# A change to a kernel

A Trainium2 kernel in raw Bass. Each change is traced through the code before it is run; then its result is given, and at the end why.

## The inputs

From the reference program:

~~~python
kernel_name = 'mk_recurrent_d2_jaxref_r4_c12e85'
~~~

The reference program's inputs, by name, type and shape:

~~~text
L0_attn_x: float32 [8, 512, 256]
L0_attn_Wq: float32 [256, 256]
L0_attn_Wk: float32 [256, 256]
L0_attn_Wv: float32 [256, 256]
L0_attn_norm_w: float32 [8, 32]
L0_attn_Wo: float32 [256, 256]
L0_attn_bo: float32 [256]
L0_attn_diff_weight: float32 []
L0_ffn_w_route: float32 [8, 256]
L0_ffn_compress: float32 [16, 256]
L0_ffn_routed: float32 [8, 256, 16]
L1_attn_W_in: float32 [3072, 256]
L1_attn_b_in: float32 [3072]
L1_attn_k_dist_emb: float32 [11, 64]
L1_attn_v_dist_emb: float32 [11, 64]
L1_attn_W_out: float32 [256, 1024]
L1_attn_b_out: float32 [256]
L1_ffn_theta: float32 [256, 256]
L1_ffn_phi: float32 [256, 256]
L1_ffn_theta_noise: float32 [256, 256]
L1_ffn_phi_noise: float32 [256, 256]
~~~

## The kernel

This version passes the check below. Parts that the changes do not touch are left out, as marked.

~~~python
from contextlib import ExitStack
import numpy as np
import concourse.bass as bass
from concourse import mybir
F32 = mybir.dt.float32
F32R = mybir.dt.float32r
I32 = mybir.dt.int32
ALU = mybir.AluOpType
ACT = mybir.ActivationFunctionType
X = mybir.AxisListType.X
P = 128
B, S, E = 8, 512, 256
KC = E // P
QT = S // P
# ... lines 15 to 18 left out
HG = 4
HALF = 4
UNITS = 16
NE, R = 8, 16
WCAT = E + NE + R
# ... lines 24 to 26 left out
PAIRS = 2
SUMS = PAIRS * HALF
# ... lines 29 to 32 left out
LAG = 2
SCALE0 = float(F0) ** -0.5
EPS32 = float(np.finfo(np.float32).eps)
H1 = 16
D1 = 64
HP = H1 // 2
NREL = 8
NS = 64
NT1 = S // NS
TOK = NS * B
TT = TOK // P
BLK = 32
# ... lines 45 to 51 left out
def stand_alone(eng, passed):
    eng.sem_inc(passed, 1)
def over_batches(eng, body, before=1, after=1):
# ... lines 55 to 77 left out
def layer0_jobs(b):
# ... lines 79 to 81 left out
    for slot, (kind, shift, k) in zip(SLOTS, JOBS):
# ... lines 83 to 85 left out
        jobs.append((slot, kind, HALF * b + shift if by_half else b + shift, k))
# ... lines 87 to 94 stand in the diff
ROOM = 16384
class Shared:
    def __init__(self, nc, ctx):
        def sb(name, shape, dt=F32):
            return ctx.enter_context(nc.sbuf_tensor(name, shape, dt))
        def rooms(*shapes):
            parts, at = [], 0
            for shape in shapes:
                size = int(np.prod(shape))
                part = room[:, at:at + size]
                names = "abc"[:len(shape)]
                if len(shape) > 1:
                    part = part.rearrange(f"p ({' '.join(names)}) -> p {' '.join(names)}",
                                          **{n: d for n, d in zip(names[:-1], shape[:-1])})
                parts.append(part)
# ... lines 110 to 119 stand in the diff
        self.kdb = self.ot[:, 6, 0:HP * 2 * NREL].rearrange("p (h c) -> p h c", h=HP)
# ... lines 121 to 168 stand in the diff
            return ctx.enter_context(nc.sbuf_tensor(name, shape, dt))
        def bank(name):
            return ctx.enter_context(nc.psum_tensor(name, [P, 512], F32))
        def sem(name):
            return ctx.enter_context(nc.semaphore(name))
# ... lines 174 to 183 left out
        pick = sb("pick", [P, HALF, BLK])
        mhalf = sb("mhalf", [P, QT])
        xb, xn = shared.xb, shared.xn
        stat, mv = sb("stat", [P, QT, 6]), sb("mv", [P, QT, 2])
        veps, rstd = sb("veps", [P, QT]), sb("rstd", [P, QT])
        negm, nmr = sb("negm", [P, QT]), sb("nmr", [P, QT])
# ... lines 190 to 197 stand in the diff
        mh, ml = sb("mh", [HG * QT, P], F32R), sb("ml", [HG * QT, P], F32R)
        probs = shared.probs
        sums = shared.sums
        wqk = sums[:, 0, 0:2, :].rearrange("p a (k n) -> p a k n", k=HALF)
        at = shared.at
# ... lines 203 to 206 left out
        ot = sb("ot", [P, KC, S])
# ... lines 208 to 210 left out
        th, sg = sb("th", [P, QT, E]), sb("sg", [P, 2, QT, E])
        s_, g_ = sg[:, 0, :, :], sg[:, 1, :, :]
        an = sg[:, :, :, :].rearrange("p a b (s h e) -> p (a b s) h e", s=2, h=HG).rearrange(
            "p (t s) h e -> p t s h e", t=QT)
        xr, x1o = sb("xr", [P, QT, E]), sb("x1o", [P, 2, E])
# ... lines 216 to 218 left out
        d_bank = bank("d_bank")
        misc = bank("misc0")
        first_banks = (a_bank, d_bank, misc, t_bank[0], t_bank[1])
        last_banks = (misc, s_bank[0], s_bank[1], s_bank[2], t_bank[0], t_bank[1])
# ... lines 223 to 225 left out
        m.w_load = sem("w_load0")
        m.wsplit = sem("wsplit0")
        m.x_load = sem("x_load0")
# ... lines 229 to 235 left out
        m.xt_psum = sem("xt_psum0")
        m.xt_high = sem("xt_high0")
        m.xt_low = sem("xt_low0")
# ... lines 239 to 254 left out
        m.exp_done = sem("exp_done0")
        m.a_done = sem("a_done0")
        m.d_done = sem("d_done0")
        m.a_evac = sem("a_evac0")
        m.d_evac = sem("d_evac0")
        m.td_psum = sem("td_psum0")
        m.recip_ok = sem("recip_ok0")
        m.ta_psum = sem("ta_psum0")
        m.an_ok = sem("an_ok0")
        m.o_ok = sem("o_ok0")
        m.ss_ok = sem("ss_ok0")
        m.ms_ok = sem("ms_ok0")
        m.rms_ok = sem("rms_ok0")
        m.ot_psum = sem("ot_psum0")
        m.ot_evac = sem("ot_evac0")
        m.prod_ok = sem("prod_ok0")
        m.ones = sem("ones0")
# ... lines 272 to 279 left out
        m.zt_evac = sem("zt_evac0")
# ... lines 281 to 283 left out
        m.wf_gate = sem("wf_gate0")
# ... lines 285 to 302 stand in the diff
# ... lines 303 to 305 left out
        def _(sp):
# ... lines 307 to 338 left out
            def load_x(b):
                wait(sp, m.xn_ok, QT * b)
                stand_alone(sp, m.sp_passed)
                sp.dma_start(xb[:, :, :], io["x"][b].rearrange("(t p) c -> p t c", p=P)).then_inc(m.x_load, 16)
            def load_residual(b):
                wait(sp, m.x1_ok, QT * b)
                stand_alone(sp, m.sp_passed)
                sp.dma_start(xr[:, :, :], io["x"][b].rearrange("(t p) c -> p t c", p=P)).then_inc(m.xr_load, 16)
# ... lines 347 to 353 stand in the diff
                park_parts(i)
                if i == 2:
# ... lines 356 to 365 stand in the diff
                            if not (isinstance(b, int) and b >= B - 2):
# ... lines 367 to 388 left out
# ... lines 389 to 402 stand in the diff
            def job(kind, i, k, bank):
# ... lines 404 to 432 left out
                if kind == "TA":
                    pe.wait_ge(m.a_evac, HALF * (i + 1))
                    for hf in range(HALF):
# ... lines 436 to 442 stand in the diff
                if kind == "ZT":
# ... lines 444 to 470 left out
            def value_step(b, hf, c):
                y = HALF * b + hf
                hg = hf // 2
                if c == 0:
                    wait(pe, m.a_evac, y)
                if hf == 0:
                    pe.wait_ge(m.v_ok, QT * b + c + 1)
                pe.wait_ge(m.exp_done, UNITS * y + 4 * c + 4)
                for h in range(HG):
                    mm = pe.matmul(a_bank[BLK * h:BLK * h + BLK, :],
# ... lines 481 to 488 stand in the diff
                for h in range(HG):
                    mm = pe.matmul(d_bank[BLK * h:BLK * h + BLK, :], pick[:, hf, :], sums[:, pair, h, :],
                                   start=first, stop=last)
                mm.then_inc(m.d_done, 1)
            prev = None
            def side(kind, i, k):
                nonlocal prev
                wait(pe, *drained(*prev))
                job(kind, i, k, misc)
                prev = (kind, i, 0 if kind in ("PROJ", "M") else k)
# ... lines 499 to 519 left out
            def body(b):
# ... lines 521 to 526 left out
                for hf in range(HALF):
                    for w in range(UNITS):
# ... lines 529 to 533 left out
                        if w % 4 == 3:
                            step = 4 * hf + w // 4 - LAG
                            if step >= 0:
# ... lines 537 to 542 stand in the diff
                                denominators(b, hf - 1, pair)
                            elif not (isinstance(b, int) and b < 1):
                                denominators(b - 1, HALF - 1, pair)
                        for (jh, jw), kind, i, k in jobs:
# ... lines 547 to 562 stand in the diff
                job(kind, i, k, last_banks[n % len(last_banks)])
        @block.scalar
        def _(act):
# ... lines 566 to 575 left out
            def side(kind, i, k, bank=misc):
# ... lines 577 to 592 left out
                if kind == "M":
                    act.wait_ge(m.m_psum, i + 1)
                    wait(act, m.m_placed, 16 * MROWS * i)
                    act.activation(mh[:, :], bank[0:HG * QT, 0:P], ACT.Copy).then_inc(m.m_high, 1)
                if kind == "DEV":
                    act.wait_ge(m.d_done, SUMS * (i + 1))
# ... lines 599 to 605 stand in the diff
                    act.activation(th[:, k, :], o[:, k, :], ACT.Square, accum_out=ss[:, k:k + 1]).then_inc(m.ss_ok, 1)
                if kind == "OT":
                    act.wait_ge(m.ot_psum, KC * i + k + 1)
# ... lines 609 to 627 left out
            def values_out(y, hf):
                act.wait_ge(m.a_done, 4 * (y + 1))
                if hf % 2:
                    act.activation(at[:, hf, :], a_bank[:, :], ACT.Copy, scale=neg_dw[:, 0:1]).then_inc(m.a_evac, 1)
                else:
                    act.activation(at[:, hf, :], a_bank[:, :], ACT.Copy).then_inc(m.a_evac, 1)
            normalise(0, range(QT))
            for n, (kind, i, k) in enumerate(FIRST_JOBS):
                side(kind, i, k, first_banks[n % len(first_banks)])
            act.wait_ge(m.fold, 5)
            def body(b):
                first = isinstance(b, int) and b < 1
                jobs = layer0_jobs(b)
                for hf in range(HALF):
                    for w in range(UNITS):
# ... lines 643 to 654 left out
                        for (jh, jw), kind, i, k in jobs:
                            if (jh, jw) == (hf, w):
                                side(kind, i, k)
# ... lines 658 to 673 stand in the diff
                    dve.bn_stats(stat[:, t, :], xb[:, t, :]).then_inc(m.stats, 1)
# ... lines 675 to 789 left out
            def body(b):
# ... lines 791 to 793 left out
                for hf in range(HALF):
                    for w in range(UNITS):
# ... lines 796 to 798 left out
                        if not (isinstance(b, int) and b >= B - 2):
                            for n in range(2):
                                if (hf, w) == STATS[n]:
# ... lines 802 to 818 stand in the diff
# ... lines 819 to 828 left out
            def add_pair(b, hf, pair):
                pool.wait_ge(m.exp_done, UNITS * (HALF * b + hf) + 8 * (pair + 1))
                wait(pool, m.d_done, SUMS * b + PAIRS * hf + pair - 1)
                for h in range(HG):
                    add = pool.tensor_tensor(sums[:, pair, h, :], probs[:, 2 * pair, h, :], probs[:, 2 * pair + 1, h, :],
                                             ALU.add)
                add.then_inc(m.sum_ok, 1)
            def add_maps(b):
                pool.wait_ge(m.an_ok, QT * (b + 1))
                wait(pool, m.ot_psum, KC * b)
                wait(pool, m.ss_ok, QT * b)
# ... lines 840 to 845 stand in the diff
                pool.tensor_tensor(z[:, :, :, :], gt[:, 6, :, :].unsqueeze(3).to_broadcast([P, QT, NE, R]),
                                   lc[:, :, NE:NE + R].unsqueeze(2).to_broadcast([P, QT, NE, R]),
                                   ALU.mult).then_inc(m.z_ok, 1)
# ... lines 849 to 876 left out
            def body(b):
# ... lines 878 to 894 left out
                add_pair(b, 2, 1)
# ... lines 896 to 910 stand in the diff
def layer1_steps():
    steps = [("V", k) for k in range(2 * TT)] + [("Q", 0), ("K", 0)]
    for hp in range(HP):
# ... lines 914 to 923 left out
def layer1(nc, io, shared, x1_dram, out):
    with ExitStack() as ctx:
        def sb(name, shape, dt=F32):
            return ctx.enter_context(nc.sbuf_tensor(name, shape, dt))
        def banks(name, n=1):
# ... lines 929 to 948 stand in the diff
        xt_h, xt_l = sb("xt_h1", [P, KC, TOK], F32R), sb("xt_l1", [P, KC, TOK], F32R)
        qt, kt = sb("qt", [P, 2, TOK]), shared.kt
# ... lines 951 to 954 left out
        ot = shared.ot
# ... lines 956 to 959 left out
# ... lines 960 to 988 stand in the diff
        m.rstd_ok = sem("rstd_ok1")
        m.xn_ok = sem("xn_ok1")
        m.xt_psum = sem("xt_psum1")
        m.xt_high = sem("xt_high1")
        m.xt_low = sem("xt_low1")
# ... lines 994 to 998 left out
        m.v_psum = sem("v_psum1")
        m.v_ok = sem("v_ok1")
# ... lines 1001 to 1036 left out
        m.pe_passed = sem("pe_passed1")
        m.stored = (m.stored_even, m.stored_odd)
# ... lines 1039 to 1042 left out
                    "PD": (m.pdt_ok, i + 1)}[kind]
# ... lines 1044 to 1050 stand in the diff
            def rows(i):
                return x1_dram.rearrange("n s c -> (n s) c").rearrange("(i t p) c -> i p t c", t=TT, p=P)[i]
            def load_x(i):
# ... lines 1054 to 1069 stand in the diff
                    stand_alone(sp, m.sp_passed)
                    sp.dma_start(o_rows[i, W_ORDER[t]], so[:, t % 2, :]).then_inc(m.stored[t % 2], 16)
# ... lines 1072 to 1075 left out
        def _(pe):
# ... lines 1077 to 1087 left out
            def transposes(i, kc, bank=misc):
                pe.wait_ge(m.xn_ok, i + 1)
                if bank is misc:
                    misc_free()
                for t in range(TT):
                    mm = pe.transpose(bank[:, t * P:(t + 1) * P], xn[:, t, kc * P:(kc + 1) * P], ident[:, :])
                mm.then_inc(m.xt_psum, 1)
                if bank is misc:
                    prev_misc[0] = ("XT", i, kc)
            def free_pr(i, kind, k):
                n = through_pr.index((kind, k))
                if n >= 2:
                    wait(pe, *drained(through_pr[n - 2][0], i, through_pr[n - 2][1]))
# ... lines 1101 to 1120 stand in the diff
                last = isinstance(i, int) and i >= NT1 - 1
# ... lines 1122 to 1129 left out
                mm.then_inc(m.r_psum, 1)
                prev_misc[0] = ("R", i, 0)
# ... lines 1132 to 1142 stand in the diff
# ... lines 1143 to 1207 left out
                              start=False, stop=True).then_inc(m.w_psum, 1)
# ... lines 1209 to 1224 stand in the diff
                    wait(act, m.qk_psum, 2 * HP * i)
# ... lines 1226 to 1228 left out
                act.activation(xt[:, kc, :], bank[:, :], ACT.Copy)
# ... lines 1230 to 1239 stand in the diff
                act.activation(ex[:, k % 2, :, :, :], sc[:, k % 2, :, :, :], ACT.Exp, scale=D1 ** -0.5).then_inc(m.ex_ok, 1)
            def body(i):
# ... lines 1242 to 1248 stand in the diff
                        if k == 0:
                            wait(act, m.o_psum, HP * i)
                        c = 512 * (k % 2)
                        act.activation(v[:, k // 2, c:c + 512], pr[:, through_pr.index(("V", k)) % 2, :],
# ... lines 1253 to 1258 stand in the diff
                        bank = pr[:, through_pr.index((kind, k)) % 2, :]
                        act.activation((qt, kt)[side][:, k % 2, :], bank, ACT.Identity,
                                       bias=bqkv[:, HP * side + k:HP * side + k + 1]).then_inc(m.qk_ok, 1)
# ... lines 1262 to 1285 left out
                act.activation(pdt[:, :], misc[:, :], ACT.Copy).then_inc(m.pdt_ok, 1)
            over_batches(act, body)
# ... lines 1288 to 1294 stand in the diff
                    dve.bn_stats(stat[:, t, :], xb[:, t, :]).then_inc(m.stats, 1)
                dve.wait_ge(m.stats, TT * (i + 1))
                wait(dve, m.veps_ok, i)
                stand_alone(dve, m.dve_passed)
                for t in range(TT):
                    dve.bn_aggr(mv[:, t, :], stat[:, t, :]).then_inc(m.aggr, 1)
# ... lines 1301 to 1394 left out
            def gate_output(i, n):
                t = W_ORDER[n]
                dve.wait_ge(m.so_ok, TT * i + n + 1)
                dve.scalar_tensor_tensor(so[:, n % 2, :], so[:, n % 2, :], 0.5, q2[:, t, :], op0=ALU.mult,
                                         op1=ALU.mult).then_inc(m.sg_ok, 1)
                dve.wait_ge(m.sg_ok, TT * i + n + 1)
# ... lines 1401 to 1424 stand in the diff
                last = isinstance(i, int) and i >= NT1 - 1
# ... lines 1426 to 1460 left out
        def _(pool):
# ... lines 1462 to 1468 stand in the diff
# ... lines 1469 to 1478 left out
            def weigh(i, k):
                pool.wait_ge(m.rc_ok, HP * i + k + 1)
                pool.tensor_tensor(ex[:, k % 2, :, :, :], ex[:, k % 2, :, :, :],
# ... lines 1482 to 1488 stand in the diff
# ... lines 1489 to 1516 left out
    kdx = np.zeros((2, D1, 2, NREL), np.float32)
    vdx = np.zeros((2, D1, HP, H1, NREL), np.float32)
    for h in range(2):
        kdx[h, :, h, :] = kd.T
        for hp in range(HP):
# ... lines 1522 to 1542 left out
    pick = np.zeros((P, HALF, BLK), np.float32)
# ... lines 1544 to 1562 left out
        shared = Shared(nc, ctx)
# ... lines 1564 to 1570 left out
    arrays, io = {}, []
# ... lines 1572 to 1580 left out
~~~

## The check

Each version is built for the chip and then run in the instruction-level simulator with its race detector on. The run must end, and the outputs must be finite and agree with the reference within bounds. A version can fail by a data race, a semaphore race, a deadlock, NaN or inf, wrong values, a read of memory that it has not written, or a refusal by the build. The simulator fills memory that was never written with NaN and refuses most reads of bytes that still belong to an earlier tile. The race detector takes semaphore waits and drains, with what follows from them, as order. Queue order serves between TensorE's matmuls and transposes, except in the row-tile case below; on another engine it does not order a compute instruction's write after an earlier compute instruction's read, whatever the distance. It also counts as data races, when nothing orders them, two engines on one PSUM bank and 32-partition quadrant, reads included; two matmuls from different row tiles of one tiling mode into one bank and quadrant; and two Pool instructions in which different Q7 cores both read or both write the same 16 partitions, the cores being counted from each operand's start partition. A wait on an engine's compute instruction covers its earlier compute instructions. Most reads of SBUF or PSUM bytes last written under another tensor's name are refused, padding included.

## Change 1, to the kernel above

~~~diff
--- before.py
+++ after.py
@@ -87,8 +87,11 @@
     return jobs
 FIRST_JOBS = [("XT", 0, 0), ("XT", 0, 1), ("PROJ", 0, 0), ("PROJ", 1, 0), ("V", 0, 0), ("V", 0, 1),
               ("PROJ", 2, 0), ("M", 0, 0)]
-LAST_JOBS = [("TD", B - 1, 0)] + [("TA", B - 1, t) for t in range(QT)] + [("OT", B - 1, 0), ("OT", B - 1, 1),
-             ("ZT", B - 1, 0)] + [("WF", B - 1, t) for t in range(QT)]
+LAST_JOBS = [("ZT", B - 1, 0), ("TA", B - 1, 0), ("TA", B - 1, 1), ("TD", B - 1, 0), ("TA", B - 1, 2), ("TA", B - 1, 3),
+             ("OT", B - 1, 0), ("OT", B - 1, 1)] + [("WF", B - 1, t) for t in range(QT)]
+TRIG = tuple((1, w) for w in (0, 1, 2, 3, 4, 8, 9, 10)) + tuple((2, w) for w in (0, 1, 2, 3, 8, 9, 10))
+WIN_PIECES = 8
+WIN_BATCHES = (1, B - 2)
 TWO_PI = (6.28125, 0.0019350051879882812, 3.019916050561733e-07)
 ROUND = 1.5 * 2.0 ** 23
 PI_BELOW = 3.1415925
@@ -110,10 +113,15 @@
                 at += size
             assert at == ROOM
             return parts
+        room_at = -(-nc.sbuf_base // 32) * 32
         room = sb("room", [P, ROOM])
+        sb("stacks", [P, 2 * HALF * HG // 2 * S])
+        assert nc.sbuf_base == room_at + 4 * (ROOM + 2 * HALF * HG // 2 * S)
+        def at(name, shape, dt, offset):
+            return nc.alloc_sbuf_tensor_at(name, shape, dt, offset=offset)[(slice(None),) * len(shape)]
         self.probs, self.sums, self.at, self.xb, self.xn = rooms(
             (4, HG, S), (2, HG, S), (HALF, S), (QT, E), (QT, E))
-        self.work, self.ot, self.q2, self.th, self.wout, self.sq, self.kt = rooms(
+        self.low, self.ot, self.q2, self.th, self.wout, self.sq, self.kt = rooms(
             (KC * 3 * H1 * D1,), (HP, TOK), (TT, E), (TT, E), (HP, E), (2, 2 * E), (2, TOK))
         self.wqn = self.ot[:, 0:4, :].rearrange("p a b -> p (a b)").rearrange("p (h c) -> p h c", h=HP)
         self.vdx = self.ot[:, 4:6, :].rearrange("p a b -> p (a b)").rearrange("p (h c) -> p h c", h=HP)
@@ -121,48 +129,84 @@
         self.ones = self.ot[:, 7, 0:P]
         halves = [part[:, i, :].rearrange("p (k n) -> p k n", k=KC) for part in (self.sq, self.kt) for i in range(2)]
         self.ang, self.turns = halves[0::2], halves[1::2]
-        self.noise = (self.q2[:, 0:KC, :], self.th[:, 0:KC, :])
         self.ident = sb("ident", [P, P])
         self.bqkv = sb("bqkv", [P, 3 * HP])
         self.apart = sb("apart", [P, BLK])
         self.own = sb("own", [P, NREL])
         self.kdx = sb("kdx", [P, 2, NREL])
+        self.win = sb("win", [P, KC, 3 * H1 * D1])
+        self.work = self.win[:, :, :].rearrange("p k n -> p (k n)")
+        wide = KC * 3 * H1 * D1
+        stacks_at = room_at + 4 * ROOM
+        self.qst = at("qst", [P, HALF, HG // 2, S], F32R, stacks_at)
+        self.kst = at("kst", [P, HALF, HG // 2, S], F32R, stacks_at + 4 * HALF * HG // 2 * S)
+        self.win_l = at("win_l", [P, KC, 3 * H1 * D1], F32R, room_at)
+        self.win_h = at("win_h", [P, KC, 3 * H1 * D1], F32R, stacks_at)
+        self.cs_h = at("cs_h", [P, KC, 2 * E], F32R, stacks_at + 4 * wide)
+        self.xb1 = at("xb1", [P, TT, E], F32, stacks_at + 4 * (wide + 2 * KC * E))
+        self.gk = sb("gk", [P, KC, H1, NREL])
+        self.halfpi = sb("halfpi", [P, 1])
+        self.consts = ctx.enter_context(nc.semaphore("consts1"))
+        self.w_high = ctx.enter_context(nc.semaphore("w_high1"))
+        self.w_low = ctx.enter_context(nc.semaphore("w_low1"))
+        self.g_psum = ctx.enter_context(nc.semaphore("g_psum1"))
+        self.g_ok = ctx.enter_context(nc.semaphore("g_ok1"))
+        self.sin_ok = ctx.enter_context(nc.semaphore("sin_ok1"))
+        self.cs_high = ctx.enter_context(nc.semaphore("cs_high1"))
+        self.x_load = ctx.enter_context(nc.semaphore("x_load1"))
+        self.x1_stored_even = ctx.enter_context(nc.semaphore("x1_stored_even"))
+        self.x1_stored_odd = ctx.enter_context(nc.semaphore("x1_stored_odd"))
+        self.x1_stored_first = ctx.enter_context(nc.semaphore("x1_stored_first"))
+        self.k_load = ctx.enter_context(nc.semaphore("k_load1"))
         self.w_load = ctx.enter_context(nc.semaphore("w_load1"))
         self.b_load = ctx.enter_context(nc.semaphore("b_load1"))
         self.theta_load = ctx.enter_context(nc.semaphore("theta_load1"))
         self.trig = ctx.enter_context(nc.semaphore("trig1"))
-    B_LOADS, THETA_LOADS = 8, 4
+    B_LOADS, K_LOADS, THETA_LOADS = 3, 4, 4
+    def load_weights(self, sp, io, n):
+        cols = slice(n * 3 * H1 * D1 // WIN_PIECES, (n + 1) * 3 * H1 * D1 // WIN_PIECES)
+        sp.dma_start(self.win[:, :, cols],
+                     io["win"].rearrange("(k p) n -> p k n", p=P)[:, :, cols]).then_inc(self.w_load, 16)
+    def load_angles(self, sp, io):
+        for dst, name in ((self.ang[0], "theta"), (self.turns[0], "theta_noise"), (self.ang[1], "phi"),
+                          (self.turns[1], "phi_noise")):
+            sp.dma_start(dst, io[name].rearrange("(k p) n -> p k n", p=P)).then_inc(self.theta_load, 16)
+        for dst, src in ((self.kdx[:, :, :], io["kdx"]), (self.bqkv[:, :], io["bqkv"]),
+                         (self.apart[:, :], io["apart"]), (self.own[:, :], io["own"])):
+            sp.dma_start(dst, src).then_inc(self.k_load, 16)
     def load_first(self, sp, io):
-        for dst, name in ((self.ang[0], "theta"), (self.noise[0], "theta_noise"), (self.ang[1], "phi"),
-                          (self.noise[1], "phi_noise")):
-            sp.dma_start(dst, io[name].rearrange("(k p) n -> p k n", p=P)).then_inc(self.theta_load, 16)
-        sp.dma_start(self.work.rearrange("p (k n) -> p k n", k=KC),
-                     io["win"].rearrange("(k p) n -> p k n", p=P)).then_inc(self.w_load, 16)
-        for dst, src in (
-                (self.wqn, io["wqn"].rearrange("(h p) c -> p h c", p=P)), (self.vdx, io["vdx"]),
-                (self.kdx[:, :, :], io["kdx"]), (self.bqkv[:, :], io["bqkv"]), (self.apart[:, :], io["apart"]),
-                (self.own[:, :], io["own"]), (self.ones, io["ones"])):
-            sp.dma_start(dst, src).then_inc(self.b_load, 16)
+        sp.dma_start(self.wqn, io["wqn"].rearrange("(h p) c -> p h c", p=P)).then_inc(self.b_load, 16)
     def load_last(self, sp, io):
-        sp.dma_start(self.wout, io["wout"].rearrange("(h p) c -> p h c", p=P)).then_inc(self.b_load, 16)
-    def less_turns(self, dve, a):
+        for dst, src in ((self.ones, io["ones"]), (self.vdx, io["vdx"]),
+                         (self.wout, io["wout"].rearrange("(h p) c -> p h c", p=P))):
+            sp.dma_start(dst, src).then_inc(self.k_load, 16)
+    def load_tokens(self, sp, x1_dram):
+        sp.dma_start(self.xb1, x1_dram.rearrange("n s c -> (n s) c").rearrange("(i t p) c -> i p t c", t=TT, p=P)[0]
+                     ).then_inc(self.x_load, 16)
+    def less_turns(self, dve, step):
+        a, op = step // 8, step % 8
         ang, turns = self.ang[a], self.turns[a]
-        if a == 0:
+        if step == 0:
             dve.wait_ge(self.theta_load, 16 * self.THETA_LOADS)
-        n = 8 * a
-        dve.tensor_tensor(ang, ang, self.noise[a], ALU.add).then_inc(self.trig, 1)
-        dve.wait_ge(self.trig, n + 1)
-        dve.tensor_scalar(turns, ang, float(1 / (2 * np.pi)), ROUND, ALU.mult, ALU.add).then_inc(self.trig, 1)
-        dve.wait_ge(self.trig, n + 2)
-        dve.tensor_scalar(turns, turns, ROUND, None, ALU.subtract).then_inc(self.trig, 1)
-        dve.wait_ge(self.trig, n + 3)
-        for i, c in enumerate(TWO_PI):
-            dve.scalar_tensor_tensor(ang, turns, -c, ang, op0=ALU.mult, op1=ALU.add).then_inc(self.trig, 1)
-            dve.wait_ge(self.trig, n + 4 + i)
-        dve.tensor_scalar(ang, ang, PI_BELOW, -PI_BELOW, ALU.min, ALU.max).then_inc(self.trig, 1)
-        if a == 0:
-            dve.wait_ge(self.trig, n + 7)
+        elif op:
+            dve.wait_ge(self.trig, step)
+        if op == 0:
+            dve.tensor_tensor(ang, ang, turns, ALU.add).then_inc(self.trig, 1)
+        if op == 1:
+            dve.tensor_scalar(turns, ang, float(1 / (2 * np.pi)), ROUND, ALU.mult, ALU.add).then_inc(self.trig, 1)
+        if op == 2:
+            dve.tensor_scalar(turns, turns, ROUND, None, ALU.subtract).then_inc(self.trig, 1)
+        if 3 <= op < 6:
+            dve.scalar_tensor_tensor(ang, turns, -TWO_PI[op - 3], ang, op0=ALU.mult, op1=ALU.add).then_inc(self.trig, 1)
+        if op == 6:
+            dve.tensor_scalar(ang, ang, PI_BELOW, -PI_BELOW, ALU.min, ALU.max).then_inc(self.trig, 1)
+        if op == 7:
             dve.scalar_tensor_tensor(turns, ang, -1.0, ang, op0=ALU.mult, op1=ALU.max).then_inc(self.trig, 1)
+    def low_weights(self, dve, n, part):
+        dve.wait_ge(self.w_high, n + 1)
+        cols = slice(part * H1 * D1, (part + 1) * H1 * D1)
+        dve.tensor_tensor(self.win_l[:, :, cols], self.win[:, :, cols],
+                          self.win_h[:, :, cols].bitcast(F32), ALU.subtract).then_inc(self.w_low, 1)
 def layer0(nc, io, io1, shared, x1_dram):
     with ExitStack() as ctx:
         def sb(name, shape, dt=F32):
@@ -190,8 +234,8 @@
         xt = sb("xt", [P, KC, S])
         xt_h, xt_l = sb("xt_h", [P, KC, S], F32R), sb("xt_l", [P, KC, S], F32R)
         qk_h, qk_l = sb("qk_h", [P, S], F32R), sb("qk_l", [P, S], F32R)
-        qst = [sb(f"qst{i}", [P, HG // 2, S], F32R) for i in range(HALF)]
-        kst = [sb(f"kst{i}", [P, HG // 2, S], F32R) for i in range(HALF)]
+        qst = [shared.qst[:, i, :, :] for i in range(HALF)]
+        kst = [shared.kst[:, i, :, :] for i in range(HALF)]
         v = sb("v", [P, QT, E])
         lc = sb("lc", [P, QT, NE + R])
         negmax = sb("negmax", [P, 2, HG, QT])
@@ -285,18 +329,18 @@
         m.sg_ok = sem("sg_ok0")
         m.xr_load = sem("xr_load0")
         m.x1_ok = sem("x1_ok0")
-        m.x1_stored_even = sem("x1_stored_even0")
-        m.x1_stored_odd = sem("x1_stored_odd0")
+        m.x1_stored_even, m.x1_stored_odd = shared.x1_stored_even, shared.x1_stored_odd
         m.sp_passed = sem("sp_passed0")
         m.dve_passed = sem("dve_passed0")
         m.pool_passed = sem("pool_passed0")
+        m.pe_passed = sem("pe_passed0")
         m.x1_stored = (m.x1_stored_even, m.x1_stored_odd)
         def x1_tile(b, t):
-            return o[:, t, :] if isinstance(b, int) and b >= B - 1 else x1o[:, t % 2, :]
+            return shared.q2[:, t, :] if isinstance(b, int) and b >= B - 1 else x1o[:, t % 2, :]
         def drained(kind, i, k):
             return {"XT": (m.xt_low, KC * i + k + 1), "PROJ": (m.qk_low, i + 1), "V": (m.lc_ok, QT * i + k + 1),
                     "M": (m.m_low, i + 1), "TD": (m.recip_ok, i + 1), "TA": (m.an_ok, QT * i + k + 1),
-                    "OT": (m.ot_evac, KC * i + k + 1), "ZT": (m.zt_evac, i + 1),
+                    "GK": (shared.g_ok, 1), "OT": (m.ot_evac, KC * i + k + 1), "ZT": (m.zt_evac, i + 1),
                     "WF": (m.wf_gate, QT * i + k + 1)}[kind]
         LOADS = 10
         GATES = 17
@@ -347,7 +391,8 @@
             def store_x1(b, t):
                 sp.wait_ge(m.x1_ok, QT * b + t + 1)
                 stand_alone(sp, m.sp_passed)
-                sp.dma_start(x1_dram[t * P:(t + 1) * P, b, :], x1_tile(b, t)).then_inc(m.x1_stored[t % 2], 16)
+                stored = shared.x1_stored_first if isinstance(b, int) and (b, t) == (B - 1, 0) else m.x1_stored[t % 2]
+                sp.dma_start(x1_dram[t * P:(t + 1) * P, b, :], x1_tile(b, t)).then_inc(stored, 16)
             sp.wait_ge(m.ones, HALF)
             load_x(1)
             for i in range(3):
@@ -356,10 +401,15 @@
                     place_max(0, 0)
                 fill_stacks(i, i)
             def body(b):
+                if isinstance(b, int) and b >= B - 1:
+                    sp.wait_ge(m.xt_psum, KC * B)
+                    shared.load_angles(sp, io1)
                 for hf, v_, kind, i, k in slots(b):
                     if kind == "PROJ":
                         park_parts(i)
                         fill_stacks(i, k)
+                        if isinstance(b, int) and b in WIN_BATCHES:
+                            shared.load_weights(sp, io1, HALF * WIN_BATCHES.index(b) + hf)
                     if kind == "M":
                         place_max(i, k)
                         if hf == 0:
@@ -389,14 +439,16 @@
             load_residual(B - 1)
             sp.wait_ge(m.a_done, 16 * B)
             sp.wait_ge(m.d_done, SUMS * B)
-            sp.wait_ge(m.xt_psum, KC * B)
             shared.load_first(sp, io1)
             sp.wait_ge(m.ta_psum, QT * B)
             shared.load_last(sp, io1)
-            for t in range(QT):
+            for t in range(2):
                 store_x1(B - 1, t)
-            for stored in m.x1_stored:
-                sp.wait_ge(stored, 16 * B * QT // 2)
+            sp.wait_ge(shared.x1_stored_even, 16 * (QT // 2) * (B - 1))
+            sp.wait_ge(shared.x1_stored_first, 16)
+            shared.load_tokens(sp, x1_dram)
+            for t in range(2, QT):
+                store_x1(B - 1, t)
         @block.tensor
         def _(pe):
             pe.wait_ge(m.w_load, 16 * LOADS)
@@ -436,7 +488,7 @@
                         mm = pe.transpose(bank[:, hf * P:(hf + 1) * P], at[:, hf, k * P:(k + 1) * P], ident[:, :])
                     mm.then_inc(m.ta_psum, 1)
                 if kind == "OT":
-                    pe.wait_ge(m.o_ok, i + 1)
+                    pe.wait_ge(m.o_ok, B - 1 + QT if isinstance(i, int) and i >= B - 1 else i + 1)
                     for t in range(QT):
                         mm = pe.transpose(bank[:, t * P:(t + 1) * P], o[:, t, k * P:(k + 1) * P], ident[:, :])
                     mm.then_inc(m.ot_psum, 1)
@@ -481,8 +533,18 @@
                                    v[:, c, hg * P + h * DH0:hg * P + (h + 1) * DH0], probs[:, c, h, :],
                                    start=(c == 0), stop=(c == 3))
                 mm.then_inc(m.a_done, 1)
+            def last_denominators(c):
+                pe.wait_ge(m.exp_done, HALF * UNITS * B - UNITS + 4 * c + 4)
+                for h in range(HG):
+                    mm = pe.matmul(d_bank[BLK * h:BLK * h + BLK, :], pick[:, HALF - 1, :], probs[:, c, h, :],
+                                   start=False, stop=(c == 3))
+                if c % 2:
+                    mm.then_inc(m.d_done, 1)
+                else:
+                    stand_alone(pe, m.pe_passed)
             def denominators(b, hf, pair):
-                first, last = (hf, pair) == (0, 0), (hf, pair) == (HALF - 1, PAIRS - 1)
+                first = (hf, pair) == (0, 0)
+                last = (hf, pair) == (HALF - 1, PAIRS - 1) and not (isinstance(b, int) and b >= B - 1)
                 if first:
                     wait(pe, m.d_evac, b)
                 pe.wait_ge(m.sum_ok, SUMS * b + PAIRS * hf + pair + 1)
@@ -537,6 +599,10 @@
                                 value_step(b, step // 4, step % 4)
                             elif not (isinstance(b, int) and b < 1):
                                 value_step(b - 1, (step + 16) // 4, (step + 16) % 4)
+                            if last and hf == HALF - 1 and w >= 7:
+                                last_denominators(w // 4 - 1)
+                            if last and (hf, w) == (HALF - 1, UNITS - 1):
+                                value_step(b, hf, 2)
                         if w in SUM_STEPS:
                             pair = SUM_STEPS.index(w)
                             if hf:
@@ -547,16 +613,25 @@
                             if (jh, jw) == (hf, w):
                                 side(kind, i, (3, 0, 1, 2)[hf] if kind == "PROJ" else k)
             over_batches(pe, body, 2, 2)
-            for step in range(16 - LAG, 16):
-                value_step(B - 1, step // 4, step % 4)
-            for pair in range(PAIRS):
-                denominators(B - 1, HALF - 1, pair)
+            last_denominators(3)
+            value_step(B - 1, HALF - 1, 3)
             wait(pe, *drained(*prev))
             pe.wait_ge(m.max_done, B * HALF * UNITS)
             pe.wait_ge(m.exp_done, B * HALF * UNITS)
             for n, (kind, i, k) in enumerate(LAST_JOBS):
                 if n >= len(last_banks):
                     pe.wait_ge(*drained(*LAST_JOBS[n - len(last_banks)]))
+                if (kind, k) == ("OT", 0):
+                    pe.wait_ge(m.td_psum, B)
+                    pe.wait_ge(m.d_evac, B)
+                    pe.wait_ge(shared.b_load, 16)
+                    pe.wait_ge(shared.k_load, 16 * shared.K_LOADS)
+                    for hp in range(HP):
+                        for kc in range(KC):
+                            mm = pe.matmul(d_bank[:, kc * P + 2 * NREL * hp:kc * P + 2 * NREL * (hp + 1)],
+                                           shared.wqn[:, hp, kc * P:(kc + 1) * P],
+                                           shared.kdx[:, :, :].rearrange("p a b -> p (a b)"), start=True, stop=True)
+                    mm.then_inc(shared.g_psum, 1)
                 if kind == "WF" and k == 0:
                     pe.wait_ge(m.ot_evac, KC * B)
                     pe.wait_ge(m.zt_evac, B)
@@ -599,7 +674,7 @@
                     wait(act, m.td_psum, i)
                     act.activation(dt_[:, :], d_bank[:, :], ACT.Copy).then_inc(m.d_evac, 1)
                 if kind == "SQ":
-                    act.wait_ge(m.o_ok, i + 1)
+                    act.wait_ge(m.o_ok, i + 1 + (k if isinstance(i, int) and i >= B - 1 else 0))
                     if k == 0:
                         wait(act, m.ms_ok, i)
                         wait(act, m.wf_gate, QT * i)
@@ -658,16 +733,35 @@
                         if not first and (hf, w) in SQUARES:
                             side("SQ", b - 1, SQUARES.index((hf, w)))
             over_batches(act, body, 2, 2)
+            side("DEV", B - 1, 0)
             values_out(HALF * B - 1, HALF - 1)
-            side("DEV", B - 1, 0)
+            act.wait_ge(shared.trig, 15)
+            act.wait_ge(shared.consts, 1)
+            act.activation(shared.turns[0], shared.turns[0], ACT.Sin, scale=-1.0,
+                           bias=shared.halfpi[:, 0:1]).then_inc(shared.sin_ok, 1)
+            act.activation(shared.ang[1], shared.ang[1], ACT.Sin).then_inc(shared.sin_ok, 1)
+            act.wait_ge(shared.w_load, 16 * WIN_PIECES)
             for n, (kind, i, k) in enumerate(LAST_JOBS):
                 side(kind, i, k, last_banks[n % len(last_banks)])
+                if (kind, k) == ("ZT", 0):
+                    for part in (2, 0):
+                        cols = slice(part * H1 * D1, (part + 1) * H1 * D1)
+                        act.activation(shared.win_h[:, :, cols], shared.win[:, :, cols], ACT.Copy).then_inc(shared.w_high, 1)
                 if (kind, k) == ("TA", QT - 1):
                     for t in range(QT):
                         side("SQ", i, t)
+                    act.wait_ge(shared.g_psum, 1)
+                    act.activation(shared.gk[:, :, :, :].rearrange("p k h r -> p (k h r)"), d_bank[:, 0:KC * P],
+                                   ACT.Copy).then_inc(shared.g_ok, 1)
+            act.activation(shared.win_h[:, :, H1 * D1:2 * H1 * D1], shared.win[:, :, H1 * D1:2 * H1 * D1],
+                           ACT.Copy).then_inc(shared.w_high, 1)
+            act.wait_ge(shared.sin_ok, 2)
+            for a, src in enumerate((shared.turns[0], shared.ang[1])):
+                act.activation(shared.cs_h[:, :, E * a:E * (a + 1)], src, ACT.Copy).then_inc(shared.cs_high, 1)
         @block.vector
         def _(dve):
             dve.memset(mhalf[:, :], -0.5).then_inc(m.mhalf_ok, 1)
+            dve.memset(shared.halfpi[:, :], float(np.pi / 2)).then_inc(shared.consts, 1)
             def norm_stats(b, tiles):
                 dve.wait_ge(m.x_load, 16 * (b + 1))
                 for t in tiles:
@@ -802,17 +896,20 @@
                                     norm_stats(b + 2, (2 * n, 2 * n + 1))
                             if (hf, w) == NORM_ENDS:
                                 norm_ends(b + 2)
+                        if last and (hf, w) in TRIG:
+                            shared.less_turns(dve, TRIG.index((hf, w)))
                         if (hf, w) in GATE:
                             gate(b, GATE.index((hf, w)))
                         for (jh, jw), kind, i, k in jobs:
                             if (jh, jw) == (hf, w):
                                 side(kind, i, k)
             over_batches(dve, body, 2, 2)
-            for n, (kind, i, k) in enumerate(LAST_JOBS):
-                if (kind, k) == ("WF", 0):
-                    shared.less_turns(dve, 0)
-                side(kind, i, k, last_banks[n % len(last_banks)])
-            shared.less_turns(dve, 1)
+            for kind, i, k in [("TD", B - 1, 0)] + [("TA", B - 1, t) for t in range(QT)]:
+                side(kind, i, k, last_banks[LAST_JOBS.index((kind, i, k)) % len(last_banks)])
+            for n, part in enumerate((2, 0)):
+                shared.low_weights(dve, n, part)
+            for k in range(QT):
+                side("WF", B - 1, k, last_banks[LAST_JOBS.index(("WF", B - 1, k)) % len(last_banks)])
         @block.gpsimd
         def _(pool):
             def rstd_of(b):
@@ -840,6 +937,14 @@
                 maps = an[:, :, :, :, :].rearrange("p t (g i) h e -> p t g i (h e)", g=2)
                 pool.tensor_tensor(o[:, :, :].rearrange("p t (g n) -> p t g n", g=2), maps[:, :, :, 0, :],
                                    maps[:, :, :, 1, :], ALU.add).then_inc(m.o_ok, 1)
+            def add_last_maps(k):
+                pool.wait_ge(m.an_ok, QT * (B - 1) + k + 1)
+                if k == 0:
+                    pool.wait_ge(m.ot_psum, KC * (B - 1))
+                    pool.wait_ge(m.ss_ok, QT * (B - 1))
+                maps = an[:, k, :, :, :].rearrange("p (g i) h e -> p g i (h e)", g=2)
+                pool.tensor_tensor(o[:, k, :].rearrange("p (g n) -> p g n", g=2), maps[:, :, 0, :],
+                                   maps[:, :, 1, :], ALU.add).then_inc(m.o_ok, 1)
             def gated(b):
                 pool.wait_ge(m.gate, GATES * (b + 1))
                 wait(pool, m.zt_psum, b)
@@ -896,15 +1001,16 @@
                 if not first:
                     residual(b - 1, 1)
                 gated(b)
-                add_pair(b, 3, 0)
+                if not last:
+                    add_pair(b, 3, 0)
                 if not (isinstance(b, int) and b >= B - 2):
                     rstd_of(b + 2)
                 if not first:
                     residual(b - 1, 2)
                     residual(b - 1, 3)
             over_batches(pool, body, 2, 2)
-            add_pair(B - 1, 3, 1)
-            add_maps(B - 1)
+            for k in range(QT):
+                add_last_maps(k)
             rms_of(B - 1)
             for k in range(QT):
                 residual(B - 1, k)
@@ -929,20 +1035,19 @@
             return ctx.enter_context(nc.psum_tensor(name, [P, n, 512], F32))
         def sem(name):
             return ctx.enter_context(nc.semaphore(name))
-        W3 = 3 * H1 * D1
-        win_h, win_l = sb("win_h", [P, KC, W3], F32R), sb("win_l", [P, KC, W3], F32R)
-        cs_h, cs_l = sb("cs_h", [P, KC, 2 * E], F32R), sb("cs_l", [P, KC, 2 * E], F32R)
+        win_h, win_l = shared.win_h, shared.win_l
+        cs_h, cs_l = shared.cs_h, sb("cs_l", [P, KC, 2 * E], F32R)
         wout = shared.wout
-        gk = sb("gk", [P, KC, H1, NREL])
+        gk = shared.gk
         ud = sb("ud", [P, E])
         beta = sb("beta", [P, H1, NREL])
         bqkv, bout = shared.bqkv, sb("bout", [P, E])
         ident, apart, own, kdx = shared.ident, shared.apart, shared.own, shared.kdx
-        mhalf, halfpi = sb("mhalf1", [P, TT]), sb("halfpi", [P, 1])
+        mhalf = sb("mhalf1", [P, TT])
         work = shared.work
         v = work[:, 0:TT * H1 * D1].rearrange("p (t n) -> p t n", t=TT)
         rm = work[:, TT * H1 * D1:].rearrange("p (h t k) -> p h t k", t=TT, h=H1)
-        xb, xn, xr = sb("xb1", [P, TT, E]), sb("xn1", [P, TT, E]), sb("xr1", [P, TT, E])
+        xb, xn, xr = shared.xb1, sb("xn1", [P, TT, E]), sb("xr1", [P, TT, E])
         stat, mv = sb("stat1", [P, TT, 6]), sb("mv1", [P, TT, 2])
         veps, rstd = sb("veps1", [P, TT]), sb("rstd1", [P, TT])
         xt = sb("xt1", [P, KC, TOK])
@@ -960,29 +1065,22 @@
         sq, q2, th = shared.sq, shared.q2, shared.th
         so = sb("so", [P, 2, E])
         wqn, vdx, kdb, ones = shared.wqn, shared.vdx, shared.kdb, shared.ones
-        ang, turns, noise = shared.ang, shared.turns, shared.noise
-        w_in = work.rearrange("p (k n) -> p k n", k=KC)
-        cs = xr[:, :, :].rearrange("p (k a) n -> p k (a n)", k=KC)
+        cs = (shared.turns[0], shared.ang[1])
         pr = banks("pr", 2)
         s_ps = banks("s_ps", 2)
         o_ps = banks("o_ps", 2)
         misc = banks("misc1")[:, 0, :]
         fin = banks("fin")[:, 0, :]
         m = Semaphores()
-        m.w_high = sem("w_high1")
-        m.w_low = sem("w_low1")
-        m.w_load, m.b_load, m.theta_load = shared.w_load, shared.b_load, shared.theta_load
+        m.w_high, m.w_low, m.k_load = shared.w_high, shared.w_low, shared.k_load
         m.bout_load = sem("bout_load1")
-        m.trig = shared.trig
-        m.sin_ok = sem("sin_ok1")
-        m.cs_high = sem("cs_high1")
+        m.cs_high = shared.cs_high
         m.cs_low = sem("cs_low1")
         m.zero_pt = sem("zero_pt1")
         m.consts_ok = sem("consts_ok1")
         m.kdb_ok = sem("kdb_ok1")
-        m.g_psum = sem("g_psum1")
-        m.g_ok = sem("g_ok1")
-        m.x_load = sem("x_load1")
+        m.g_psum, m.g_ok = shared.g_psum, shared.g_ok
+        m.x_load = shared.x_load
         m.stats = sem("stats1")
         m.aggr = sem("aggr1")
         m.veps_ok = sem("veps_ok1")
@@ -1044,7 +1142,7 @@
         steps = layer1_steps()
         through_pr = [x for x in steps if x[0] in "VQKF"] + [("W", 1), ("W", 2)]
         assert len(through_pr) % 2 == 0
-        BLOADS, TLOADS = shared.B_LOADS, shared.THETA_LOADS
+        KLOADS = shared.K_LOADS + shared.B_LOADS
         block = ctx.enter_context(nc.Block())
         @block.sync
         def _(sp):
@@ -1054,16 +1152,16 @@
                 wait(sp, m.xn_ok, i)
                 stand_alone(sp, m.sp_passed)
                 sp.dma_start(xb[:, :, :], rows(i)).then_inc(m.x_load, 16)
-            load_x(0)
             sp.dma_start(bout[:, :], io["bout"].partition_broadcast(P)).then_inc(m.bout_load, 16)
             def body(i):
-                if isinstance(i, int) and i == 0:
-                    sp.wait_ge(m.cs_low, 1)
                 wait(sp, m.x2_ok, TT * i)
                 stand_alone(sp, m.sp_passed)
                 sp.dma_start(xr[:, :, :], rows(i)).then_inc(m.xr_load, 16)
                 if not (isinstance(i, int) and i >= NT1 - 1):
                     load_x(i + 1)
+                if isinstance(i, int) and i == 0:
+                    sp.wait_ge(shared.x1_stored_even, 16 * (B * QT // 2 - 1))
+                    sp.wait_ge(shared.x1_stored_odd, 16 * (B * QT // 2))
                 o_rows = out.rearrange("n s c -> (n s) c").rearrange("(i t p) c -> i t p c", t=TT, p=P)
                 for t in range(TT):
                     sp.wait_ge(m.x2_ok, TT * i + t + 1)
@@ -1101,20 +1199,14 @@
                 elif not (isinstance(i, int) and i < 1):
                     wait(pe, *drained(through_pr[n - 2][0], i - 1, through_pr[n - 2][1]))
                 return pr[:, n % 2, :]
-            pe.wait_ge(m.b_load, 16 * BLOADS)
-            for hp in range(HP):
-                for kc in range(KC):
-                    pe.matmul(o_ps[:, 0, kc * P + 2 * NREL * hp:kc * P + 2 * NREL * (hp + 1)],
-                              wqn[:, hp, kc * P:(kc + 1) * P], kdx[:, :, :].rearrange("p a b -> p (a b)"),
-                              start=True, stop=True)
-            for kc in range(KC):
-                transposes(0, kc, (misc, fin)[kc])
+            pe.wait_ge(m.k_load, 16 * KLOADS)
             pe.wait_ge(m.kdb_ok, HP)
             for hp in range(HP):
                 mm = pe.matmul(o_ps[:, 1, 2 * NREL * hp:2 * NREL * (hp + 1)], ones, kdb[:, hp, :],
                                start=True, stop=True)
             mm.then_inc(m.g_psum, 1)
-            pe.wait_ge(m.g_ok, 2)
+            for kc in range(KC):
+                transposes(0, kc, (misc, fin)[kc])
             pe.wait_ge(m.w_low, 1)
             pe.wait_ge(m.zero_pt, 2)
             def body(i):
@@ -1132,11 +1224,12 @@
                 for kind, k in steps:
                     if isinstance(i, int) and i == 0 and (kind, k) == ("Q", 0):
                         pe.wait_ge(m.w_low, 3)
+                        pe.wait_ge(m.xt_low, KC)
                         for hp in range(HP):
                             mm = pe.matmul(fin[:, 0:E], vdx[:, hp, :], wout[:, hp, :], start=(hp == 0), stop=(hp == HP - 1))
                         mm.then_inc(m.g_psum, 1)
                     if isinstance(i, int) and i == 0 and (kind, k) == ("F", 0):
-                        pe.wait_ge(m.cs_low, 1)
+                        pe.wait_ge(m.cs_low, 2)
                     if kind == "V":
                         t, half = k // 2, k % 2
                         c = 2 * H1 * D1 + 512 * half
@@ -1209,16 +1302,6 @@
             over_batches(pe, body)
         @block.scalar
         def _(act):
-            act.wait_ge(m.w_load, 16)
-            for part in (2, 0, 1):
-                cols = slice(part * H1 * D1, (part + 1) * H1 * D1)
-                act.activation(win_h[:, :, cols], w_in[:, :, cols], ACT.Copy).then_inc(m.w_high, 1)
-            act.wait_ge(m.trig, 15)
-            act.wait_ge(m.consts_ok, 2)
-            act.activation(cs[:, :, 0:E], turns[0], ACT.Sin, scale=-1.0, bias=halfpi[:, 0:1]).then_inc(m.sin_ok, 1)
-            act.activation(cs[:, :, E:2 * E], ang[1], ACT.Sin).then_inc(m.sin_ok, 1)
-            act.wait_ge(m.sin_ok, 2)
-            act.activation(cs_h[:, :, :], cs, ACT.Copy).then_inc(m.cs_high, 1)
             def transposed(i, kc, bank=misc):
                 act.wait_ge(m.xt_psum, KC * i + kc + 1)
                 if kc == 0:
@@ -1230,10 +1313,8 @@
                 act.activation(xt_h[:, kc, :], bank[:, :], ACT.Copy).then_inc(m.xt_high, 1)
             for kc in range(KC):
                 transposed(0, kc, (misc, fin)[kc])
-            act.wait_ge(m.g_psum, 1)
-            act.activation(gk[:, :, :, :].rearrange("p k h r -> p (k h r)"), o_ps[:, 0, 0:KC * P], ACT.Copy).then_inc(m.g_ok, 1)
+            act.wait_ge(m.g_psum, 2)
             act.activation(beta[:, :, :].rearrange("p h r -> p (h r)"), o_ps[:, 1, 0:P], ACT.Copy).then_inc(m.g_ok, 1)
-            act.wait_ge(m.w_low, 3)
             def exp_pair(i, k):
                 act.wait_ge(m.sub_ok, HP * i + k + 1)
                 wait(act, m.pt_ok, 4 * (HP * i + k - 1))
@@ -1242,7 +1323,7 @@
                 last = isinstance(i, int) and i >= NT1 - 1
                 for kind, k in steps:
                     if isinstance(i, int) and i == 0 and (kind, k) == ("Q", 0):
-                        act.wait_ge(m.g_psum, 2)
+                        act.wait_ge(m.g_psum, 3)
                         act.activation(ud[:, :], fin[:, 0:E], ACT.Copy).then_inc(m.g_ok, 1)
                     if kind == "V":
                         act.wait_ge(m.v_psum, 2 * TT * i + k + 1)
@@ -1253,6 +1334,8 @@
                                        ACT.Copy).then_inc(m.v_ok, 1)
                     if kind in ("Q", "K"):
                         side = int(kind == "K")
+                        if isinstance(i, int) and (i, kind, k) == (0, "K", 0):
+                            act.wait_ge(m.cs_low, 2)
                         n = 2 * HP * i + 2 * k + side
                         act.wait_ge(m.qk_psum, n + 1)
                         wait(act, m.s_psum, HP * i + k - 1)
@@ -1288,7 +1371,6 @@
         @block.vector
         def _(dve):
             dve.memset(mhalf[:, :], -0.5).then_inc(m.consts_ok, 1)
-            dve.memset(halfpi[:, :], float(np.pi / 2)).then_inc(m.consts_ok, 1)
             def norm_stats(i):
                 dve.wait_ge(m.x_load, 16 * (i + 1))
                 for t in range(TT):
@@ -1401,24 +1483,20 @@
                 if n == 0:
                     dve.wait_ge(m.xr_load, 16 * (i + 1))
                 dve.tensor_tensor(so[:, n % 2, :], so[:, n % 2, :], xr[:, t, :], ALU.add).then_inc(m.x2_ok, 1)
-            def low_weights(n, part):
-                dve.wait_ge(m.w_high, n + 1)
-                cols = slice(part * H1 * D1, (part + 1) * H1 * D1)
-                dve.tensor_tensor(win_l[:, :, cols], w_in[:, :, cols], win_h[:, :, cols].bitcast(F32),
-                                  ALU.subtract).then_inc(m.w_low, 1)
-            dve.wait_ge(m.b_load, 16 * BLOADS)
+            norm_stats(0)
+            dve.wait_ge(m.k_load, 16 * KLOADS)
             for hp in range(HP):
                 dve.tensor_scalar(kdb[:, hp, :], kdx[:, :, :].rearrange("p a b -> p (a b)"), bqkv[:, hp:hp + 1], None,
                                   ALU.mult).then_inc(m.kdb_ok, 1)
-            low_weights(0, 2)
-            norm_stats(0)
-            low_weights(1, 0)
+            dve.wait_ge(m.cs_high, 2)
+            for a in range(2):
+                cols = slice(E * a, E * (a + 1))
+                dve.tensor_tensor(cs_l[:, :, cols], cs[a], cs_h[:, :, cols].bitcast(F32),
+                                  ALU.subtract).then_inc(m.cs_low, 1)
             normalise(0)
             for kc in range(KC):
                 low_parts(0, kc, (misc, fin)[kc])
-            low_weights(2, 1)
-            dve.wait_ge(m.cs_high, 1)
-            dve.tensor_tensor(cs_l[:, :, :], cs, cs_h[:, :, :].bitcast(F32), ALU.subtract).then_inc(m.cs_low, 1)
+            shared.low_weights(dve, 2, 1)
             dve.wait_ge(m.g_ok, 2)
             dve.wait_ge(m.bout_load, 16)
             def body(i):
@@ -1462,7 +1540,7 @@
             for i in range(2):
                 pool.memset(pt[i][:, :, :, :], 0.0).then_inc(m.zero_pt, 1)
                 pool.wait_ge(m.zero_pt, i + 1)
-            pool.wait_ge(m.consts_ok, 2)
+            pool.wait_ge(m.consts_ok, 1)
             pool.wait_ge(m.x_load, 16)
             def rstd_of(i):
                 pool.wait_ge(m.aggr, TT * (i + 1))
@@ -1482,7 +1560,7 @@
                                    rc[:, k % 2, :, :].unsqueeze(3).to_broadcast([P, 2, TT, BLK]),
                                    ALU.mult).then_inc(m.p_ok, 1)
             rstd_of(0)
-            pool.wait_ge(m.b_load, 16 * BLOADS)
+            pool.wait_ge(m.k_load, 16 * KLOADS)
             pool.wait_ge(m.w_low, 3)
             def body(i):
                 last = isinstance(i, int) and i >= NT1 - 1
~~~

### Trace

1. The diff, hunk by hunk.
- LAST_JOBS is reordered; TRIG, WIN_PIECES and WIN_BATCHES are added.
- `Shared` places `stacks` after `room`, with aliases `qst`, `kst`, `win_l`, `win_h`, `cs_h`, `xb1`; `win` is new and `work` is now a view of it.
- Semaphores move to `Shared`; `k_load`, `consts` and `x1_stored_first` are new. Loads are split into `load_weights`, `load_angles`, `load_first`, `load_last` and `load_tokens`. `less_turns` becomes single steps.
- Layer 0: the last x1 tiles go to `q2`; the last denominators come straight from `probs`; OT waits on a per-tile `o_ok`; PE computes gk in `d_bank`; ACT takes over Sin, win_h and cs_h; DVE takes over win_l parts 2 and 0.
- Layer 1: set-up shrinks, ACT's `act.wait_ge(m.w_low, 3)` goes, and `cs_low` counts to 2.

2. Layout in floats. The stacks hold 2*4*2*512 = 8192. qst takes 4096 and kst 4096. win_h is 2*3072 = 6144, cs_h 1024 and xb1 1024, which again sum to 8192. In the room, win_l covers 0..6143, inside probs (0..8191). The ot view covers 6144..10239, q2 10240..11263, th up to 12287, wout 12288..14335 over `at`, sq over xb, and kt over xn. The shapes fit, and each alias is written under its own name before it is read.

3. Do the angle loads hit live xb or xn? `sp.wait_ge(m.xt_psum, KC * B)` covers the last transposes of xn, which follow normalisation of xb. It closes. The noise now goes into `turns`, which step 0 adds before step 1 overwrites it.

4. TRIG has 8 + 7 = 15 entries. Step 0 waits for theta_load 64. Step 1 waits for trig 1, step 9 for 9, and step 14 for 14. ACT waits for trig 15 and consts 1 before Sin. The counts agree.

5. load_weights: n = 4*index + hf gives 0..7, so 8 DMAs, and ACT waits for 16*8 = 128, the full total. No partial wait is printed on w_load.

6. x1 stores: even stores before the last batch number 2*7 = 14, and SP waits for 224. Tile 0 of the last batch uses `x1_stored_first`, with a wait for 16. Tile 2 is issued only after both waits. Layer 1 later waits for even 16*15 and odd 16*16, the full totals. The token load reads rows 0 to 63 of each batch's sequence in the flattened order as far as tile 0 of batch 0; that was stored earlier and is covered by the even wait. It closes.

7. b_load now has one DMA, wqn, and PE waits for 16. It closes.

8. k_load: can different DMAs meet one wait? `load_angles` issues four DMAs (`kdx`, `bqkv`, `apart`, `own`), each `.then_inc(self.k_load, 16)`, totalling 64. `load_last` issues three more (`ones`, `vdx`, `wout`) on the same semaphore, for a total of 112. PE, at `("OT", 0)`, has `pe.wait_ge(shared.k_load, 16 * shared.K_LOADS)`, which is 64, before it reads `shared.kdx`.

9. Is load_last held back until that wait has passed? SP reaches it after `sp.wait_ge(m.ta_psum, QT * B)`. In LAST_JOBS the four TA jobs are at indices 1, 2, 4 and 5, and OT 0 is at index 6. PE therefore raises ta_psum to 32 before it comes to the k_load wait, and SP may issue ones, vdx and wout while PE has yet to wait.

10. Has something already established the first 64? DVE waits only on theta_load, a different semaphore. Between the two groups SP has no wait on k_load itself. The Trainium skill's DMA page says completion is not FIFO per issuing engine, and that two DMAs in flight on one semaphore can fill each other's count. If no other wait orders the two groups, kdx may be missing while bqkv, apart, own and ones give 4*16 = 64. The wait could then be met by different increments. In usual timing kdx landed long before.

11. The later waits for KLOADS = 4 + 3 = 7, or 112, are full totals and are sound.

12. d_bank for gk: PE waits for td_psum and d_evac at B before writing. TD reads `dt_` and goes to another bank. ACT evacuates d_bank after g_psum 1. It closes. OT waits for o_ok 7 + 4 = 11, and the pool increments once per tile after 7 batches. It agrees.

13. last_denominators: the increments at c = 1 and c = 3 give two d_done, which replace the two pairs. c = 0, 1, 2 fall at w = 7, 11, 15, and c = 3 follows the body. The exp_done target for c = 3 is 512 - 16 + 16 = 512. It agrees.

14. Layer 1's removed ACT wait: `v = work[:, 0:TT * H1 * D1]` lies over `win`, so v of t = 1 occupies flat 1024..2047. `shared.low_weights(dve, 2, 1)` reads `self.win[:, :, 1024:2048]`, whose k = 0 part is the same bytes. ACT writes V steps 2 and 3 there after v_psum. PE waits for w_low 3 only before `("Q", 0)`, after all eight V steps. DVE issues low_weights(2, 1) after low_parts, so xt_low does not cover it.

15. Does another ACT line restore the order? `act.wait_ge(m.g_psum, 2)` follows kdb_ok, which precedes low_weights part 1. The `("K", 0)` wait on cs_low comes after V. Nothing printed orders the read against the write, so this is a data race on SBUF, reached in layer 1's first iteration.

16. Two suspects stand. The shared k_load count is met at the end of layer 0, before any layer 1 code, and, if nothing else orders the two groups, its missing order holds on every schedule. The v-over-win overlap comes later and would be a data race. The forecast is a semaphore race on k_load, with the data race as the runner-up.

Verdict before the run: it fails with a semaphore race (chance of passing: 6 in 100).

### Result

The version failed with a data race.

~~~text
RaceCondition: Single-core race (core 0)
WRITE(win) without proper synchronization with prior op READ(win) which is DVE instruction #955, but this WRITE is only synchronized with DVE instructions through #954.
Prior Instruction I-9911 : DVE TensorTensor wait:S[w_high1]>=3 out=[dt.float32r@win_l_51_set+1024:[[6144, 128], [3072, 2], [1, 1024]]] in=[dt.float32@win_set+1024:[[6144, 128], [3072, 2], [1, 1024]], dt.float32@win_h_52_set+1024:[[6144, 128], [3072, 2], [1, 1024]]] op=AluOpType.subtract  update:S[w_low1]++1
Current Instruction I-9390 : ACT Activation wait:S[v_psum1]>=3 out=[dt.float32@win_set+1024:[[6144, 128], [1, 512]]] in=[dt.float32@pr_set:[[1024, 128], [1, 512]], 0, 1, 0] func=ActivationFunctionType.Copy  update:S[v_ok1]++1
~~~

## Trying a fix

Steps 14 and 15 found it: `I-9911` is `low_weights(dve, 2, 1)` reading `win` from 1024, and `I-9390`, with `v_psum1` >= 3, is V step 2 writing `v` there. Restoring ACT's `w_low` wait orders them; steps 8 to 10's `k_load` gets a wait too.

~~~diff
--- before.py
+++ after.py
@@ -442,4 +442,5 @@
             shared.load_first(sp, io1)
             sp.wait_ge(m.ta_psum, QT * B)
+            sp.wait_ge(shared.k_load, 16 * shared.K_LOADS)
             shared.load_last(sp, io1)
             for t in range(2):
@@ -1316,4 +1317,5 @@
             act.wait_ge(m.g_psum, 2)
             act.activation(beta[:, :, :].rearrange("p h r -> p (h r)"), o_ps[:, 1, 0:P], ACT.Copy).then_inc(m.g_ok, 1)
+            act.wait_ge(m.w_low, 3)
             def exp_pair(i, k):
                 act.wait_ge(m.sub_ok, HP * i + k + 1)
~~~

The third `w_low` increment follows DVE's last read of `win`, so every V copy comes after it. DVE needs only the third `w_high` and ACT's earlier transposes, so no cycle arises. SP's wait for 64 on `k_load` puts `load_last`'s increments after the four that PE counts, and those loads are already issued. The remaining risk is a later hidden fault, such as reuse of `q2` while x1 stores read it; `bout_load`, issued behind them, likely orders that. Chance of passing: 77 in 100.

The patched version passed the check.

The run confirms that the data race is gone, and no other failure showed (not run on a chip). The restored `w_low` wait cures it. It stands before the whole V loop, so V steps 0 and 1, whose columns part 1 does not read, wait too; a wait before V step 2 would also serve. The `k_load` line was not tested alone, and no run reported that fault. The word "only" in the note on cycles was too strong: before that subtract DVE also waits for `x_load`, `k_load` and `cs_high`, and none of these needs the restored wait. The layer 1 lines that write `q2` are left out, so the remark on `bout_load` cannot be checked here.

## Why change 1 failed

The check takes waits, and what follows from them, as order, so an overwrite on ACT needs a wait that covers DVE's last read. In the passing kernel that was ACT's `act.wait_ge(m.w_low, 3)` before its loop, which change 1 deleted.

A chip could be harmed (not run): the Trainium skill's architecture overview calls unsynced access by independent engines a real hazard, and an early write would corrupt `win_l`.

The trace in hindsight. Steps 14 and 15 reached the reported pair with the right columns. Step 16 went wrong in its ranking: it put `k_load` first because "its missing order holds on every schedule", and forecast that this would be the failure reported.

The failing run reported the later data race instead; why is not shown. By the rule for a wait on at least a count, it would be enough for `load_last`'s increments to be ordered after PE's wait or after the four that it counts; the trace looked only for a wait on `k_load` itself and did not follow what other waits prove. The patched version adds an explicit wait for the second order, so its pass does not tell whether the check would have objected. The `w_low` finding was the firmer one: a deleted wait with a proven overlap of bytes.

Step 6 also goes wrong on the tiles: rows 0 to 63 of each batch's sequence is right, but it then takes the read to end at tile 0 of batch 0, stored earlier. `x1_dram[t * P:(t + 1) * P, b, :]` puts the sequence first, so the first 512 flattened rows are positions 0 to 63 of all eight batches, from tile 0 of each. Its conclusion stands: even 16*14 and the first-tile semaphore cover them.

To carry over. When a change deletes a wait on one engine, list the bytes that engine later reads or writes, under any name, and check that each conflicting access on another engine is still ordered with it, by a wait that remains or by what follows from one.
